# A change to a kernel

A Trainium2 kernel in raw Bass. Each change is traced through the code before it is run; then its result is given, and at the end why.

## The inputs

From the reference program:

~~~python
kernel_name = 'mk_seq_postln_d1_jaxref_r8_56b916'
_drawn_inputs = setup_inputs
def setup_inputs(seed: int=0):
    np.random.seed(seed)
    _w = jnp.asarray
    def _L0_attn_setup():
        import jax, jax.numpy as jnp
        import numpy as np
        D_MODEL = 256
        N_QUERY = 4
        N_HEAD = 8
        D_HEAD = D_MODEL // (N_QUERY * N_HEAD)
        D_KV = D_HEAD * N_HEAD
        BATCH, SEQ = (2, 256)
        key = jax.random.key(seed)
        ks = jax.random.split(key, 5)
        w_scale = 1.0 / np.sqrt(D_MODEL).astype(np.float32)
        x = jax.random.normal(ks[0], (BATCH, SEQ, D_MODEL), jnp.float32)
        Wq = jax.random.normal(ks[1], (D_MODEL, D_MODEL), jnp.float32) * w_scale
        Wk = jax.random.normal(ks[2], (D_KV, D_MODEL), jnp.float32) * w_scale
        Wv = jax.random.normal(ks[3], (D_KV, D_MODEL), jnp.float32) * w_scale
        memory = jax.random.normal(ks[4], (D_KV, D_KV), jnp.float32) * 0.02
        memory_norm = jnp.ones((D_KV, 1), jnp.float32)
        memory_weight = jnp.ones((1,), jnp.float32)
        return dict(x=x, Wq=Wq, Wk=Wk, Wv=Wv, memory=memory, memory_norm=memory_norm, memory_weight=memory_weight)
    _L0_attn_in = _L0_attn_setup()
    def _L0_ffn_setup():
        import jax, jax.numpy as jnp
        import numpy as np
        D_MODEL = 256
        D_EXPERT = 1024
        EPS = 1e-08
        def ternary_quant(w):
            scale = jnp.mean(jnp.abs(w)) + EPS
            q = jnp.clip(jnp.round(w / scale), -1.0, 1.0) * scale
            return w + jax.lax.stop_gradient(q - w)
        key = jax.random.key(seed)
        k_x, k_up, k_gate, k_down = jax.random.split(key, 4)
        std_in = 1.0 / np.sqrt(D_MODEL)
        std_exp = 1.0 / np.sqrt(D_EXPERT)
        return {'x': jax.random.normal(k_x, (4, 256, D_MODEL), dtype=jnp.float32), 'W_up': jax.random.normal(k_up, (D_EXPERT, D_MODEL), dtype=jnp.float32) * std_in, 'W_gate': jax.random.normal(k_gate, (D_EXPERT, D_MODEL), dtype=jnp.float32) * std_in, 'W_down': jax.random.normal(k_down, (D_MODEL, D_EXPERT), dtype=jnp.float32) * std_exp}
    _L0_ffn_in = _L0_ffn_setup()
    _d = {'L0_attn_x': _L0_attn_in['x'], 'L0_attn_Wq': _L0_attn_in['Wq'], 'L0_attn_Wk': _L0_attn_in['Wk'], 'L0_attn_Wv': _L0_attn_in['Wv'], 'L0_attn_memory': _L0_attn_in['memory'], 'L0_attn_memory_norm': _L0_attn_in['memory_norm'], 'L0_attn_memory_weight': _L0_attn_in['memory_weight'], 'L0_ffn_W_up': _L0_ffn_in['W_up'], 'L0_ffn_W_gate': _L0_ffn_in['W_gate'], 'L0_ffn_W_down': _L0_ffn_in['W_down']}
    _x0 = _d['L0_attn_x']
    _d['L0_attn_x'] = jax.random.normal(jax.random.fold_in(jax.random.key(seed), 1), (2, 1024, 256), dtype=_x0.dtype)
    del _x0
    return _d
def setup_inputs(seed=0):
    import zlib
    import numpy as np
    out = dict(_drawn_inputs(seed))
    spreads = {'L0_attn_memory_norm': (1.0, 0.2)}
    factors = {}
    for name, (base, spread) in spreads.items():
        noise = np.random.default_rng([zlib.crc32(name.encode()), seed]).standard_normal(out[name].shape)
        drawn = base * np.exp(spread * noise) if base else spread * noise
        out[name] = jnp.asarray(drawn.astype(out[name].dtype))
    for name, factor in factors.items():
        out[name] = (out[name] * factor).astype(out[name].dtype)
    return out
~~~

## The kernel

This version passes the check below. Parts that the changes do not touch are left out, as marked.

~~~python
from contextlib import ExitStack
import concourse.bass as bass
from concourse import mybir
F32 = mybir.dt.float32
BF16 = mybir.dt.bfloat16
FP16 = mybir.dt.float16
ALU = mybir.AluOpType
ACT = mybir.ActivationFunctionType
AX = mybir.AxisListType
P = 128
BATCH, SEQ, DM = 2, 1024, 256
NQ, NH, DH = 4, 8, 8
DKV = NH * DH
DE = 1024
SCALE = float(1.0 / (DH ** 0.5))
LN_EPS = 1e-5
Q_EPS = 1e-8
PIECES = 3
HALF = 512
CHUNKS = BATCH * SEQ // HALF
TPC = HALF // P
KC = DM // P
PROD_ROWS = PIECES * PIECES * DH
MAX_ROW = 96
ROWS = MAX_ROW + PIECES
TB = SEQ // P
HG = 4
ITERS = (SEQ // HALF) * NQ
QUADS = 4 * ITERS
TILES = TB * HG
PAIRS = HG * TPC
PSLOTS = 16
VW = 32
ER = DE // P
CONSTS = 9
FINE = 2.0 ** -11
def attention_ffn_kernel(nc, x, Wq, Wk, Wv, memory, memory_norm, memory_weight, W_up, W_gate, W_down, out):
    with ExitStack() as ctx:
        def sb(name, shape, dt=F32):
            return ctx.enter_context(nc.sbuf_tensor(name, shape, dt))
        def sem(name):
            return ctx.enter_context(nc.semaphore(name))
        xr = sb("xr", [P, BATCH * SEQ // P, DM])
# ... lines 44 to 49 left out
        identf = sb("identf", [P, P])
# ... lines 51 to 57 left out
        w1 = sb("w1", [P, 4])
        wraw = sb("wraw", [P, 3, DM])
        WT = sb("WT", [P, KC, 3 * P])
        memd = sb("memd", [P, 130])
        pcs = [sb(f"pcs{j}", [P, PIECES, HALF], BF16) for j in range(3)]
        rest = [sb(f"rest{j}", [P, HALF]) for j in range(3)]
        elu_e = [sb(f"elu_e{j}", [P, HALF]) for j in range(2)]
        sig = [sb(f"sig{j}", [P, HALF]) for j in range(2)]
        amem = sb("amem", [P, 2, DM])
        rmem = sb("rmem", [P, 2, 4])
        xT = prob[:, 0:4, :].rearrange("p (k c) s -> p k c s", k=KC)
        fraw = sb("fraw", [P, ER * DM])
        tern = sb("tern", [P, 3, ER * DM], BF16)
        tneg = sb("tneg", [P, ER * DM], BF16)
        wsum = sb("wsum", [P, 3])
# ... lines 73 to 86 left out
        coarse = sb("coarse", [P, 1])
        zc = fraw[:, 0:KC * HALF].rearrange("p (k s) -> p k s", k=KC)
        ps = ctx.enter_context(nc.psum_tensor("ps", [P, 8, HALF], F32))
        DOWN_BANKS = (4, 7)
        ACC, MISC_SLOT, SEL0 = 7, 12, 64
        MISC = 4 + MISC_SLOT % 3
        def slot_of(t):
            return t + (t >= MISC_SLOT)
        qd = nc.dram_tensor("q_pieces", (PIECES, BATCH, ITERS, DKV, HALF), BF16, kind="Internal").ap()
        kd = nc.dram_tensor("k_pieces", (PIECES, BATCH, DKV, SEQ), BF16, kind="Internal").ap()
        x_in = [sem(f"x_in{c}") for c in range(CHUNKS)]
        zero_rows = sem("zero_rows")
        memd_zero, w_in, mem_in, mw_in = sem("memd_zero"), sem("w_in"), sem("mem_in"), sem("mw_in")
        ident_ready, const_ready = sem("ident_ready"), sem("const_ready")
        wt_ready, wt_copied = sem("wt_ready"), sem("wt_copied")
        xt_ready, xt_copied = sem("xt_ready"), sem("xt_copied")
        proj_ready, hi_done, v_done = sem("proj_ready"), sem("hi_done"), sem("v_done")
        rest_done, mid_done, lo_done = sem("rest_done"), sem("mid_done"), sem("lo_done")
        neg_done, exp_done, em_done, sig_done = sem("neg_done"), sem("exp_done"), sem("em_done"), sem("sig_done")
        pc_out = [sem(f"pc_out{j}") for j in range(3)]
        mem_ready, mem_scaled, xr_done = sem("mem_ready"), sem("mem_scaled"), sem("xr_done")
        w_step, rm_step = sem("w_step"), sem("rm_step")
        kop_in = [sem(f"kop_in{b}") for b in range(BATCH)]
# ... lines 110 to 113 left out
        score_b, prob_done, pv_done = sem("score_b"), sem("prob_done"), sem("pv_done")
        acc_saved, sel_ready, rden_done, sel_used = sem("acc_saved"), sem("sel_ready"), sem("rden_done"), sem("sel_used")
        f_in, fsum_done, fsum_all, fscale_step = sem("f_in"), sem("fsum_done"), sem("fsum_all"), sem("fscale_step")
# ... lines 117 to 119 left out
        z_done, zt_ready, zhi_done, zrest_done, zp_done = sem("z_done"), sem("zt_ready"), sem("zhi_done"), sem("zrest_done"), sem("zp_done")
# ... lines 121 to 125 left out
        f_dram = [W_up.rearrange("(p r) d -> p (r d)", r=ER), W_gate.rearrange("(p r) d -> p (r d)", r=ER),
                  W_down.rearrange("(c p) e -> p c e", p=P)]
        def fraw_to(w):
            return fraw[:, :].rearrange("p (c e) -> p c e", c=KC) if w == 2 else fraw[:, :]
        def at(i, c, k):
            return i + (c + k) // 4, (c + k) % 4
        def is_last(i):
            return isinstance(i, int) and i == ITERS - 1
        def chunk(g):
            b, hs = g % 2, g // 2
            return b, hs, slice(TB * b + TPC * hs, TB * b + TPC * (hs + 1))
        def zbank(g, kc):
            return (2 if g == 0 else 5) + kc
        def is_first(i, c):
            return isinstance(i, int) and 4 * i + c == 0
        def exists(i, c, k):
            return not isinstance(i, int) or 4 * i + c + k < QUADS
        def all_quads(eng, quad):
# ... lines 144 to 152 left out
        def _(sp):
# ... lines 154 to 163 left out
            def load_qop(i, c):
                b, hg = c // 2, c % 2
                for a in range(PIECES):
                    src = qd[a, b, i, hg * HG * DH:(hg + 1) * HG * DH, :].rearrange("(h d) s -> d h s", d=DH)
                    for k in range(PIECES):
                        r = DH * (PIECES * a + k)
                        sp.dma_start(qop[r:r + DH, c, :, :], src).then_inc(qop_in[c], 16)
            for ch in range(CHUNKS):
                b, hs = ch // 2, ch % 2
                for j in range(3):
# ... lines 174 to 177 left out
                    else:
                        dst = kd[:, b, :, hs * HALF:(hs + 1) * HALF].rearrange("a f s -> f a s")
                        sp.dma_start(dst, pcs[2][0:DKV, :, :]).then_inc(pc_out[j], 16)
                if ch == 0:
                    sp.wait_ge(zero_rows, 2)
                    sp.wait_ge(pc_out[0], 16)
                    load_qop(0, 0)
                    load_qop(0, 1)
                if ch == 2:
                    sp.wait_ge(pc_out[0], 16 * 3)
                    load_qop(0, 2)
                if hs == 1:
                    sp.wait_ge(pc_out[2], 16 * (ch + 1))
                    for k in range(PIECES):
                        src = kd[k, b].rearrange("(h d) t -> d h t", d=DH)
                        for a in range(PIECES):
                            r = DH * (PIECES * a + k)
                            sp.dma_start(kop[r:r + DH, b, :, :], src).then_inc(kop_in[b], 16)
            for j in range(2):
                sp.wait_ge(pc_out[j], 16 * CHUNKS)
            def move_max(i, c):
                sp.wait_ge(mt_copied, 4 * i + c + 1)
                for a in range(PIECES):
                    sp.dma_start(qop[MAX_ROW + a:MAX_ROW + a + 1, c, :, :].rearrange("o h s -> o (h s)"),
                                 mrow[PAIRS * a:PAIRS * (a + 1), c % 2, :]).then_inc(mrow_in[c], 16)
            def quad(i, c):
                if exists(i, c, 3):
                    sp.wait_ge(score_b, TILES * (4 * i + c))
                    load_qop(*at(i, c, 3))
                if exists(i, c, 1):
                    move_max(*at(i, c, 1))
# ... lines 209 to 217 left out
        def _(pool):
# ... lines 219 to 236 left out
            def add_mem(ch):
                for st in range(TPC):
                    n = TPC * ch + st
                    pool.wait_ge(mem_scaled, n + 1)
                    pool.tensor_tensor(xr[:, n, :], xr[:, n, :], amem[:, n % 2, :], ALU.add).then_inc(xr_done, 1)
            for ch in range(CHUNKS):
                for j in range(3):
                    np_ = P if j < 2 else DKV
                    pool.wait_ge(mid_done, 3 * ch + j + 1)
                    pool.tensor_tensor(pcs[j][0:np_, 2, :], rest[j][0:np_, :], pcs[j][0:np_, 1, :], ALU.subtract).then_inc(lo_done, 1)
                for j in range(2):
                    pool.wait_ge(exp_done, 2 * ch + j + 1)
                    pool.tensor_scalar(elu_e[j][:, :], elu_e[j][:, :], -1.0, None, ALU.add).then_inc(em_done, 1)
                if ch:
                    add_mem(ch - 1)
            add_mem(CHUNKS - 1)
            def split_max(i, c):
                q = 4 * i + c
                if not (isinstance(i, int) and q < 2):
                    pool.wait_ge(mt_ready, q - 1)
                pool.wait_ge(max_done, PAIRS * (q + 1))
                m, pc = mx[:, c % 2, :], mpc[:, c % 2, :]
                pool.tensor_tensor(pc[:, 0:PAIRS], m, zeros[:, :], ALU.add).then_inc(split_step, 1)
                pool.wait_ge(split_step, 4 * q + 1)
                pool.tensor_tensor(mrest[:, :], m, pc[:, 0:PAIRS], ALU.subtract).then_inc(split_step, 1)
# ... lines 262 to 273 left out
            def quad(i, c):
                if exists(i, c, 1):
                    split_max(*at(i, c, 1))
                if isinstance(i, int) and i == 0 and c > 0:
                    if c == 1:
                        pool.wait_ge(fscale_step, 3)
                    ternary(c - 1)
# ... lines 281 to 300 left out
        def _(act):
            act.dma_start(fraw_to(0), f_dram[0]).then_inc(f_in, 16)
            for kc in range(KC):
                act.wait_ge(wt_ready, kc + 1)
                nc.scalar.activation(WT[:, kc, :], ps[:, kc, 0:3 * P], ACT.Copy).then_inc(wt_copied, 1)
            for ch in range(CHUNKS):
                b, hs = ch // 2, ch % 2
                for kc in range(KC):
                    act.wait_ge(xt_ready, KC * ch + kc + 1)
                    if ch >= 2:
                        act.wait_ge(proj_ready, 4 * (ch - 1))
                    nc.scalar.activation(xT[:, kc, ch % 2, :], ps[:, kc, :], ACT.Copy).then_inc(xt_copied, 1)
                for j in range(3):
                    np_ = P if j < 2 else DKV
                    act.wait_ge(proj_ready, 4 * ch + j + 1)
                    if ch:
                        act.wait_ge(pc_out[j], 16 * ch)
                    nc.scalar.activation(pcs[j][0:np_, 0, :], ps[0:np_, 2 + j, :], ACT.Copy).then_inc(hi_done, 1)
                for j in range(3):
                    np_ = P if j < 2 else DKV
                    act.wait_ge(rest_done, 3 * ch + j + 1)
                    nc.scalar.activation(pcs[j][0:np_, 1, :], rest[j][0:np_, :], ACT.Copy).then_inc(mid_done, 1)
                    if j < 2:
                        if ch:
                            act.wait_ge(sig_done, 2 * (ch - 1) + j + 1)
                        nc.scalar.activation(elu_e[j][:, :], ps[:, 2 + j, :], ACT.Relu, scale=-1.0).then_inc(neg_done, 1)
                act.wait_ge(proj_ready, 4 * ch + 4)
                act.wait_ge(const_ready, CONSTS)
                nc.scalar.activation(vop[:, b, hs * TPC:(hs + 1) * TPC, :, 0:DH],
                                     ps[:, 5, 0:TPC * DKV].rearrange("p (t h d) -> p t h d", t=TPC, h=NH),
                                     ACT.Copy).then_inc(v_done, 1)
                for j in range(2):
                    act.wait_ge(neg_done, 2 * ch + j + 1)
                    nc.scalar.activation(elu_e[j][:, :], elu_e[j][:, :], ACT.Exp, scale=-1.0).then_inc(exp_done, 1)
                if ch == 0:
                    act.wait_ge(mw_in, 16)
                    nc.scalar.activation(w1[:, 1:2], w1[:, 0:1], ACT.Exp, scale=-1.0).then_inc(w_step, 1)
            for w in range(3):
                act.wait_ge(f_in, 16 * (w + 1))
                nc.scalar.activation(tern[:, w, :], fraw[:, :], ACT.Abs, accum_out=wsum[:, w:w + 1]).then_inc(fsum_done, 1)
                act.wait_ge(fsum_done, w + 1)
                if w < 2:
                    act.dma_start(fraw_to(w + 1), f_dram[w + 1]).then_inc(f_in, 16)
            act.dma_start(fraw_to(0), f_dram[0]).then_inc(f_in2, 16)
            def high_pieces(g):
                for kc in range(KC):
                    act.wait_ge(zt_ready, KC * g + kc + 1)
                    if g >= 2:
                        act.wait_ge(gate_ready, ER * (g - 1))
                    nc.scalar.activation(zp[:, g % 2, 0, kc, :], ps[:, zbank(g, kc), :], ACT.Copy).then_inc(zhi_done, 1)
            def save_acc(i, c):
# ... lines 352 to 384 left out
        def _(dve):
# ... lines 386 to 388 left out
            def memory_weight_sigmoid():
                dve.wait_ge(w_step, 1)
                v.tensor_scalar(w1[:, 1:2], w1[:, 1:2], 1.0, None, ALU.add).then_inc(w_step, 1)
                dve.wait_ge(w_step, 2)
                v.reciprocal(w1[:, 2:3], w1[:, 1:2]).then_inc(w_step, 1)
                dve.wait_ge(w_step, 3)
                v.tensor_scalar(w1[:, 3:4], w1[:, 2:3], -1.0, 1.0, ALU.mult, ALU.add).then_inc(w_step, 1)
            def scale_mem(ch):
                for st in range(TPC):
                    n = TPC * ch + st
                    num = ps[:, 6 + n % 2, 0:260].rearrange("p (f c) -> p f c", f=2)
                    dve.wait_ge(mem_ready, n + 1)
                    rm = rmem[:, n % 2, :].rearrange("p (f m) -> p f m", f=2)
                    v.reciprocal(rm, num[:, :, P:P + 2]).then_inc(rm_step, 1)
                    dve.wait_ge(rm_step, 2 * n + 1)
                    v.tensor_scalar(rmem[:, n % 2, :], rmem[:, n % 2, :], w1[:, 2:3], None, ALU.mult).then_inc(rm_step, 1)
                    dve.wait_ge(rm_step, 2 * n + 2)
                    if n >= 2:
                        dve.wait_ge(xr_done, n - 1)
                    v.tensor_tensor(amem[:, n % 2, :].rearrange("p (f m k) -> p f m k", f=2, m=2),
                                    num[:, :, 0:P].rearrange("p f (m k) -> p f m k", m=2),
                                    rm.unsqueeze(3).broadcast_to([P, 2, 2, DKV]), ALU.mult).then_inc(mem_scaled, 1)
            for ch in range(CHUNKS):
                for j in range(3):
                    np_ = P if j < 2 else DKV
                    dve.wait_ge(hi_done, 3 * ch + j + 1)
                    if ch:
                        dve.wait_ge(lo_done, 3 * (ch - 1) + j + 1)
                    v.tensor_tensor(rest[j][0:np_, :], ps[0:np_, 2 + j, :], pcs[j][0:np_, 0, :], ALU.subtract).then_inc(rest_done, 1)
                if ch == 1:
                    memory_weight_sigmoid()
                if ch:
                    scale_mem(ch - 1)
                for j in range(2):
                    dve.wait_ge(em_done, 2 * ch + j + 1)
                    v.scalar_tensor_tensor(out=sig[j][:, :], in0=ps[:, 2 + j, :], scalar=0.0, in1=elu_e[j][:, :],
                                           op0=ALU.max, op1=ALU.add).then_inc(sig_done, 1)
            scale_mem(CHUNKS - 1)
            def take_max(i, c, pairs):
                q = 4 * i + c
                for p in pairs:
                    dve.wait_ge(score_a, PAIRS * q + p + 1)
                    if p == 0 and not (isinstance(i, int) and q < 2):
                        dve.wait_ge(split_step, 4 * (q - 1))
                    v.tensor_reduce(mx[:, c % 2, p:p + 1], ps[:, 2 * (p % 2):2 * (p % 2) + 2, :],
                                    AX.XY, ALU.max, negate=True).then_inc(max_done, 1)
            def copy_mt(i, c):
                q = 4 * i + c
                dve.wait_ge(mt_ready, q + 1)
                if not (isinstance(i, int) and q < 2):
                    if isinstance(i, int) and i == 0:
                        dve.wait_ge(mrow_in[(c - 2) % 4], 16 * PIECES)
                    elif c >= 2:
                        dve.wait_ge(mrow_in[c - 2], 16 * PIECES * (i + 1))
                    else:
                        dve.wait_ge(mrow_in[c + 2], 16 * PIECES * i)
                v.tensor_copy(mrow[:, c % 2, :], ps[0:PIECES * PAIRS, MISC, 0:P // 2].bitcast(BF16)).then_inc(mt_copied, 1)
            def normalize(i, c):
                q = 4 * i + c
                sel = ps[:, MISC, SEL0:SEL0 + TPC * HG * 9].rearrange("p (t h w) -> p t h w", t=TPC, h=HG)
                dve.wait_ge(sel_ready, q + 1)
                v.reciprocal(rden[:, :, :], sel[:, :, :, DH]).then_inc(rden_done, 1)
                dve.wait_ge(rden_done, q + 1)
                v.tensor_tensor(attn[:, i, c // 2, :, HG * DH * (c % 2):HG * DH * (c % 2 + 1)].rearrange("p t (h d) -> p t h d", h=HG),
                                sel[:, :, :, 0:DH], rden[:, :, :].unsqueeze(3).broadcast_to([P, TPC, HG, DH]),
                                ALU.mult).then_inc(sel_used, 1)
            def quad(i, c):
                has_max = exists(i, c, 2)
                if has_max:
                    take_max(*at(i, c, 2), range(0, 6))
                if exists(i, c, 1):
                    copy_mt(*at(i, c, 1))
                if not is_first(i, c):
                    normalize(*at(i, c, -1))
                if has_max:
                    take_max(*at(i, c, 2), range(6, PAIRS))
                if is_last(i) and c == 2:
                    copy_weights(0, 4)
                    norm_attention(0)
                    norm_attention(1)
                if is_last(i) and c == 3:
                    copy_weights(4, 2)
                    rest_pieces(0)
                    norm_attention(2)
# ... lines 473 to 522 left out
            def norm_out(g):
                b, _, tiles = chunk(g)
                dve.wait_ge(y2_done, 2 * (g + 1))
                if g >= 2:
                    dve.wait_ge(out_done[b], 16)
                layer_norm(CHUNKS + g, xr[:, tiles, :], yout[:, b, :, :], yout_done)
            take_max(0, 0, range(PAIRS))
            take_max(0, 1, range(0, 4))
            copy_mt(0, 0)
            take_max(0, 1, range(4, PAIRS))
            dve.wait_ge(fsum_all, 1)
            v.tensor_scalar(wscale[:, :, 0], ps[:, MISC, 0:3], 1.0 / (DE * DM), Q_EPS, ALU.mult, ALU.add).then_inc(fscale_step, 1)
            dve.wait_ge(fscale_step, 1)
            v.tensor_scalar(wscale[:, :, 1], wscale[:, :, 0], 0.5, None, ALU.mult).then_inc(fscale_step, 1)
            v.tensor_scalar(wscale[:, :, 2], wscale[:, :, 0], -0.5, None, ALU.mult).then_inc(fscale_step, 1)
            all_quads(dve, quad)
            make_hidden(0)
# ... lines 540 to 550 left out
        def _(pe):
            pe.wait_ge(ident_ready, 2)
            pe.wait_ge(w_in, 48)
            for kc in range(KC):
                for f in range(3):
                    last = pe.transpose(ps[:, kc, P * f:P * (f + 1)], wraw[:, f, P * kc:P * (kc + 1)], identf[:, :])
                last.then_inc(wt_ready, 1)
            def read_memory(ch):
                pe.wait_ge(mem_in, 64)
                pe.wait_ge(sig_done, 2 * ch + 2)
                for st in range(TPC):
                    n = TPC * ch + st
                    if n >= 2:
                        pe.wait_ge(mem_scaled, n - 1)
                    for f in range(2):
                        last = pe.matmul(ps[:, 6 + n % 2, 130 * f:130 * (f + 1)], sig[f][:, P * st:P * (st + 1)],
                                         memd[:, :], start=True, stop=True)
                    last.then_inc(mem_ready, 1)
            for ch in range(CHUNKS):
                pe.wait_ge(x_in[ch], 16)
                for kc in range(KC):
                    if ch == 0:
                        pe.wait_ge(wt_copied, kc + 1)
                    else:
                        pe.wait_ge(xt_copied, KC * (ch - 1) + kc + 1)
                    for st in range(TPC):
                        last = pe.transpose(ps[:, kc, P * st:P * (st + 1)], xr[:, TPC * ch + st, P * kc:P * (kc + 1)], identf[:, :])
                    last.then_inc(xt_ready, 1)
                pe.wait_ge(xt_copied, KC * (ch + 1))
                for j in range(3):
                    np_ = P if j < 2 else DKV
                    if ch and j < 2:
                        pe.wait_ge(sig_done, 2 * (ch - 1) + j + 1)
                    elif ch:
                        pe.wait_ge(rest_done, 3 * ch)
                    for kc in range(KC):
                        last = pe.matmul(ps[0:np_, 2 + j, :], WT[:, kc, P * j:P * j + np_], xT[:, kc, ch % 2, :],
                                         start=(kc == 0), stop=(kc == KC - 1))
                    last.then_inc(proj_ready, 1)
                if ch:
                    pe.wait_ge(v_done, ch)
                for st in range(TPC):
                    for kc in range(KC):
                        last = pe.matmul(ps[:, 5, DKV * st:DKV * (st + 1)], xT[:, kc, ch % 2, P * st:P * (st + 1)],
                                         WT[:, kc, 2 * P + DKV:3 * P], start=(kc == 0), stop=(kc == KC - 1))
                last.then_inc(proj_ready, 1)
                if ch:
                    read_memory(ch - 1)
            read_memory(CHUNKS - 1)
            def max_scores(i, c, pairs):
                q, b, hg = 4 * i + c, c // 2, c % 2
                for p in pairs:
                    j, st = p // TPC, p % TPC
                    if p == 0:
                        pe.wait_ge(qop_in[c], 16 * PIECES * PIECES * (i + 1))
                    if not (is_first(i, c) and p < 2):
                        pe.wait_ge(max_done, PAIRS * q + p - 1)
                    for half in range(2):
                        last = pe.matmul(ps[:, 2 * (p % 2) + half, :], qop[0:MAX_ROW, c, j, P * st:P * (st + 1)],
                                         kop[0:MAX_ROW, b, HG * hg + j, HALF * half:HALF * (half + 1)], start=True, stop=True)
                    last.then_inc(score_a, 1)
            def turn_max(i, c):
                q = 4 * i + c
                pe.wait_ge(split_step, 4 * (q + 1))
                pe.transpose(ps[:, MISC, 0:P // 2].bitcast(BF16), mpc[:, c % 2, :], identb[:, :]).then_inc(mt_ready, 1)
# ... lines 616 to 620 left out
            def scores(i, c, t):
                q, b, hg, tb, j = 4 * i + c, c // 2, c % 2, t // HG, t % HG
                if t == 0:
                    pe.wait_ge(mrow_in[c], 16 * PIECES * (i + 1))
                before = slot_of(t) - 3
                if before == MISC_SLOT:
                    misc_read(i, c)
                elif before >= 0 or not is_first(i, c):
                    pe.wait_ge(prob_done, TILES * q + before + 1 - (before > MISC_SLOT))
                pe.matmul(ps[:, 4 + slot_of(t) % 3, :], kop[0:ROWS, b, HG * hg + j, P * tb:P * (tb + 1)],
                          qop[0:ROWS, c, j, :], start=True, stop=True).then_inc(score_b, 1)
# ... lines 632 to 648 left out
            def quad(i, c):
                for tb in range(TB):
                    if HG * tb == MISC_SLOT:
                        pe.wait_ge(prob_done, TILES * (4 * i + c) + MISC_SLOT - 2)
                        if not is_first(i, c):
                            select(*at(i, c, -1))
                        if exists(i, c, 1):
                            turn_max(*at(i, c, 1))
                    scores(i, c, HG * tb)
                    if exists(i, c, 2):
                        max_scores(*at(i, c, 2), [2 * tb])
                    scores(i, c, HG * tb + 1)
                    scores(i, c, HG * tb + 2)
                    if exists(i, c, 2):
                        max_scores(*at(i, c, 2), [2 * tb + 1])
                    scores(i, c, HG * tb + 3)
                    if is_last(i) and c == 2 and tb in (1, 3):
                        turn_up_gate(tb // 2)
                    if is_last(i) and c == 3 and tb == 1:
                        turn_down()
                    if is_last(i) and c == 3 and tb == 2:
                        turn_rows(0)
                    if tb:
                        times_v(i, c, tb - 1)
                    elif not is_first(i, c):
                        times_v(*at(i, c, -1), TB - 1)
            def turn_up_gate(w):
                pe.wait_ge(tern_step, 9)
                pe.wait_ge(max_done, PAIRS * QUADS)
                for kc in range(KC):
                    for r in range(ER):
                        last = pe.transpose(ps[:, KC * w + kc, :].bitcast(BF16)[:, P * r:P * (r + 1)],
                                            tern[:, w, DM * r + P * kc:DM * r + P * (kc + 1)], identb[:, :])
                    last.then_inc(tt_ready, 1)
# ... lines 683 to 717 left out
            def down(g):
# ... lines 719 to 724 left out
                for st in range(TPC):
# ... lines 726 to 728 left out
                                         start=(r == 0), stop=(r == ER - 1))
                    if st % 2:
                        last.then_inc(down_ready, 1)
            pe.wait_ge(xt_copied, KC * CHUNKS)
            pe.wait_ge(sig_done, 2 * CHUNKS)
            pe.wait_ge(rest_done, 3 * CHUNKS)
            pe.wait_ge(v_done, CHUNKS)
            pe.wait_ge(mem_scaled, TPC * CHUNKS)
            pe.wait_ge(kop_in[0], 16 * PIECES * PIECES)
            pe.wait_ge(const_ready, CONSTS)
            max_scores(0, 0, range(PAIRS))
            max_scores(0, 1, range(0, 4))
            turn_max(0, 0)
            max_scores(0, 1, range(4, PAIRS))
            pe.wait_ge(fsum_done, 3)
            pe.wait_ge(mt_copied, 1)
            pe.matmul(ps[:, MISC, 0:3], ones[:, :], wsum[:, :], start=True, stop=True).then_inc(fsum_all, 1)
            pe.wait_ge(fscale_step, 1)
            pe.wait_ge(kop_in[1], 16 * PIECES * PIECES)
            all_quads(pe, quad)
            times_v(ITERS - 1, 3, TB - 1)
            pe.wait_ge(prob_done, TILES * QUADS)
            up_gate(0)
            select(ITERS - 1, 3)
# ... lines 753 to 758 left out
_INS = ["L0_attn_x", "L0_attn_Wq", "L0_attn_Wk", "L0_attn_Wv", "L0_attn_memory", "L0_attn_memory_norm",
        "L0_attn_memory_weight", "L0_ffn_W_up", "L0_ffn_W_gate", "L0_ffn_W_down"]
def kernel(**inputs):
# ... lines 762 to 767 left out
    for name in _INS:
        a = _np.ascontiguousarray(inputs[name])
        arrays[f"in_{name}"] = a
        args.append(nc.dram_tensor(f"in_{name}", a.shape, _mybir.dt.from_np(a.dtype), kind="ExternalInput").ap())
    args.append(nc.dram_tensor("out_0", (2, 1024, 256), _mybir.dt.float32, kind="ExternalOutput").ap())
# ... lines 773 to 776 left out
~~~

## The check

Each version is built for the chip and then run in the instruction-level simulator with its race detector on. The run must end, and the outputs must be finite and agree with the reference within bounds. A version can fail by a data race, a semaphore race, a deadlock, NaN or inf, wrong values, a read of memory that it has not written, or a refusal by the build. The simulator fills memory that was never written with NaN and refuses most reads of bytes that still belong to an earlier tile.

## Change 1, to the kernel above

~~~diff
--- before.py
+++ after.py
@@ -88,8 +88,14 @@
         zc = fraw[:, 0:KC * HALF].rearrange("p (k s) -> p k s", k=KC)
         ps = ctx.enter_context(nc.psum_tensor("ps", [P, 8, HALF], F32))
         DOWN_BANKS = (4, 7)
-        ACC, MISC_SLOT, SEL0 = 7, 12, 64
+        ACC, MISC_SLOT, SEL0 = 7, 20, 64
         MISC = 4 + MISC_SLOT % 3
+        def x_bank(ch, kc):
+            return kc if ch < 2 else 4 + kc
+        def proj_bank(ch, j):
+            return ((2, 3, 4, 5), (6, 7, 4, 5), (6, 7, 5, 4), (6, 7, 5, 4))[ch][j]
+        def mem_bank(ch, st):
+            return st % 2 if ch < 2 else 4 + st % 2
         def slot_of(t):
             return t + (t >= MISC_SLOT)
         qd = nc.dram_tensor("q_pieces", (PIECES, BATCH, ITERS, DKV, HALF), BF16, kind="Internal").ap()
@@ -182,7 +188,6 @@
                     sp.wait_ge(zero_rows, 2)
                     sp.wait_ge(pc_out[0], 16)
                     load_qop(0, 0)
-                    load_qop(0, 1)
                 if ch == 2:
                     sp.wait_ge(pc_out[0], 16 * 3)
                     load_qop(0, 2)
@@ -193,6 +198,8 @@
                         for a in range(PIECES):
                             r = DH * (PIECES * a + k)
                             sp.dma_start(kop[r:r + DH, b, :, :], src).then_inc(kop_in[b], 16)
+                if ch == 1:
+                    load_qop(0, 1)
             for j in range(2):
                 sp.wait_ge(pc_out[j], 16 * CHUNKS)
             def move_max(i, c):
@@ -202,7 +209,8 @@
                                  mrow[PAIRS * a:PAIRS * (a + 1), c % 2, :]).then_inc(mrow_in[c], 16)
             def quad(i, c):
                 if exists(i, c, 3):
-                    sp.wait_ge(score_b, TILES * (4 * i + c))
+                    if not is_first(i, c):
+                        sp.wait_ge(score_b, TILES * (4 * i + c))
                     load_qop(*at(i, c, 3))
                 if exists(i, c, 1):
                     move_max(*at(i, c, 1))
@@ -244,12 +252,11 @@
                     np_ = P if j < 2 else DKV
                     pool.wait_ge(mid_done, 3 * ch + j + 1)
                     pool.tensor_tensor(pcs[j][0:np_, 2, :], rest[j][0:np_, :], pcs[j][0:np_, 1, :], ALU.subtract).then_inc(lo_done, 1)
-                for j in range(2):
-                    pool.wait_ge(exp_done, 2 * ch + j + 1)
-                    pool.tensor_scalar(elu_e[j][:, :], elu_e[j][:, :], -1.0, None, ALU.add).then_inc(em_done, 1)
-                if ch:
-                    add_mem(ch - 1)
-            add_mem(CHUNKS - 1)
+                if ch == 1:
+                    add_mem(0)
+                    add_mem(1)
+                if ch > 1:
+                    add_mem(ch)
             def split_max(i, c):
                 q = 4 * i + c
                 if not (isinstance(i, int) and q < 2):
@@ -303,44 +310,52 @@
             for kc in range(KC):
                 act.wait_ge(wt_ready, kc + 1)
                 nc.scalar.activation(WT[:, kc, :], ps[:, kc, 0:3 * P], ACT.Copy).then_inc(wt_copied, 1)
-            for ch in range(CHUNKS):
-                b, hs = ch // 2, ch % 2
+            def copy_x(ch):
                 for kc in range(KC):
                     act.wait_ge(xt_ready, KC * ch + kc + 1)
                     if ch >= 2:
                         act.wait_ge(proj_ready, 4 * (ch - 1))
-                    nc.scalar.activation(xT[:, kc, ch % 2, :], ps[:, kc, :], ACT.Copy).then_inc(xt_copied, 1)
+                    nc.scalar.activation(xT[:, kc, ch % 2, :], ps[:, x_bank(ch, kc), :], ACT.Copy).then_inc(xt_copied, 1)
+            def sum_weight(w):
+                act.wait_ge(f_in, 16 * (w + 1))
+                nc.scalar.activation(tern[:, w, :], fraw[:, :], ACT.Abs, accum_out=wsum[:, w:w + 1]).then_inc(fsum_done, 1)
+                act.wait_ge(fsum_done, w + 1)
+                if w < 2:
+                    act.dma_start(fraw_to(w + 1), f_dram[w + 1]).then_inc(f_in, 16)
+            copy_x(0)
+            for ch in range(CHUNKS):
+                b, hs = ch // 2, ch % 2
                 for j in range(3):
                     np_ = P if j < 2 else DKV
                     act.wait_ge(proj_ready, 4 * ch + j + 1)
                     if ch:
                         act.wait_ge(pc_out[j], 16 * ch)
-                    nc.scalar.activation(pcs[j][0:np_, 0, :], ps[0:np_, 2 + j, :], ACT.Copy).then_inc(hi_done, 1)
+                    nc.scalar.activation(pcs[j][0:np_, 0, :], ps[0:np_, proj_bank(ch, j), :], ACT.Copy).then_inc(hi_done, 1)
+                if ch == 0:
+                    copy_x(1)
                 for j in range(3):
                     np_ = P if j < 2 else DKV
                     act.wait_ge(rest_done, 3 * ch + j + 1)
                     nc.scalar.activation(pcs[j][0:np_, 1, :], rest[j][0:np_, :], ACT.Copy).then_inc(mid_done, 1)
-                    if j < 2:
-                        if ch:
-                            act.wait_ge(sig_done, 2 * (ch - 1) + j + 1)
-                        nc.scalar.activation(elu_e[j][:, :], ps[:, 2 + j, :], ACT.Relu, scale=-1.0).then_inc(neg_done, 1)
                 act.wait_ge(proj_ready, 4 * ch + 4)
                 act.wait_ge(const_ready, CONSTS)
                 nc.scalar.activation(vop[:, b, hs * TPC:(hs + 1) * TPC, :, 0:DH],
-                                     ps[:, 5, 0:TPC * DKV].rearrange("p (t h d) -> p t h d", t=TPC, h=NH),
+                                     ps[:, proj_bank(ch, 3), 0:TPC * DKV].rearrange("p (t h d) -> p t h d", t=TPC, h=NH),
                                      ACT.Copy).then_inc(v_done, 1)
+                for j in range(2):
+                    if ch:
+                        act.wait_ge(sig_done, 2 * (ch - 1) + j + 1)
+                    nc.scalar.activation(elu_e[j][:, :], ps[:, proj_bank(ch, j), :], ACT.Relu, scale=-1.0).then_inc(neg_done, 1)
                 for j in range(2):
                     act.wait_ge(neg_done, 2 * ch + j + 1)
                     nc.scalar.activation(elu_e[j][:, :], elu_e[j][:, :], ACT.Exp, scale=-1.0).then_inc(exp_done, 1)
                 if ch == 0:
                     act.wait_ge(mw_in, 16)
                     nc.scalar.activation(w1[:, 1:2], w1[:, 0:1], ACT.Exp, scale=-1.0).then_inc(w_step, 1)
-            for w in range(3):
-                act.wait_ge(f_in, 16 * (w + 1))
-                nc.scalar.activation(tern[:, w, :], fraw[:, :], ACT.Abs, accum_out=wsum[:, w:w + 1]).then_inc(fsum_done, 1)
-                act.wait_ge(fsum_done, w + 1)
-                if w < 2:
-                    act.dma_start(fraw_to(w + 1), f_dram[w + 1]).then_inc(f_in, 16)
+                if ch:
+                    sum_weight(ch - 1)
+                if ch in (1, 2):
+                    copy_x(ch + 1)
             act.dma_start(fraw_to(0), f_dram[0]).then_inc(f_in2, 16)
             def high_pieces(g):
                 for kc in range(KC):
@@ -393,37 +408,34 @@
                 v.reciprocal(w1[:, 2:3], w1[:, 1:2]).then_inc(w_step, 1)
                 dve.wait_ge(w_step, 3)
                 v.tensor_scalar(w1[:, 3:4], w1[:, 2:3], -1.0, 1.0, ALU.mult, ALU.add).then_inc(w_step, 1)
-            def scale_mem(ch):
-                for st in range(TPC):
-                    n = TPC * ch + st
-                    num = ps[:, 6 + n % 2, 0:260].rearrange("p (f c) -> p f c", f=2)
-                    dve.wait_ge(mem_ready, n + 1)
-                    rm = rmem[:, n % 2, :].rearrange("p (f m) -> p f m", f=2)
-                    v.reciprocal(rm, num[:, :, P:P + 2]).then_inc(rm_step, 1)
-                    dve.wait_ge(rm_step, 2 * n + 1)
-                    v.tensor_scalar(rmem[:, n % 2, :], rmem[:, n % 2, :], w1[:, 2:3], None, ALU.mult).then_inc(rm_step, 1)
-                    dve.wait_ge(rm_step, 2 * n + 2)
-                    if n >= 2:
-                        dve.wait_ge(xr_done, n - 1)
-                    v.tensor_tensor(amem[:, n % 2, :].rearrange("p (f m k) -> p f m k", f=2, m=2),
-                                    num[:, :, 0:P].rearrange("p f (m k) -> p f m k", m=2),
-                                    rm.unsqueeze(3).broadcast_to([P, 2, 2, DKV]), ALU.mult).then_inc(mem_scaled, 1)
-            for ch in range(CHUNKS):
-                for j in range(3):
-                    np_ = P if j < 2 else DKV
-                    dve.wait_ge(hi_done, 3 * ch + j + 1)
-                    if ch:
-                        dve.wait_ge(lo_done, 3 * (ch - 1) + j + 1)
-                    v.tensor_tensor(rest[j][0:np_, :], ps[0:np_, 2 + j, :], pcs[j][0:np_, 0, :], ALU.subtract).then_inc(rest_done, 1)
-                if ch == 1:
-                    memory_weight_sigmoid()
+            def scale_mem(ch, st):
+                n = TPC * ch + st
+                num = ps[:, mem_bank(ch, st), 0:260].rearrange("p (f c) -> p f c", f=2)
+                dve.wait_ge(mem_ready, n + 1)
+                rm = rmem[:, n % 2, :].rearrange("p (f m) -> p f m", f=2)
+                v.reciprocal(rm, num[:, :, P:P + 2]).then_inc(rm_step, 1)
+                dve.wait_ge(rm_step, 2 * n + 1)
+                v.tensor_scalar(rmem[:, n % 2, :], rmem[:, n % 2, :], w1[:, 2:3], None, ALU.mult).then_inc(rm_step, 1)
+                dve.wait_ge(rm_step, 2 * n + 2)
+                if n >= 2:
+                    dve.wait_ge(xr_done, n - 1)
+                v.tensor_tensor(amem[:, n % 2, :].rearrange("p (f m k) -> p f m k", f=2, m=2),
+                                num[:, :, 0:P].rearrange("p f (m k) -> p f m k", m=2),
+                                rm.unsqueeze(3).broadcast_to([P, 2, 2, DKV]), ALU.mult).then_inc(mem_scaled, 1)
+            def take_rest(ch, j):
+                np_ = P if j < 2 else DKV
+                dve.wait_ge(hi_done, 3 * ch + j + 1)
                 if ch:
-                    scale_mem(ch - 1)
+                    dve.wait_ge(lo_done, 3 * (ch - 1) + j + 1)
+                v.tensor_tensor(rest[j][0:np_, :], ps[0:np_, proj_bank(ch, j), :], pcs[j][0:np_, 0, :], ALU.subtract).then_inc(rest_done, 1)
+            def elu(ch):
+                for j in range(2):
+                    dve.wait_ge(exp_done, 2 * ch + j + 1)
+                    v.tensor_scalar(elu_e[j][:, :], elu_e[j][:, :], -1.0, None, ALU.add).then_inc(em_done, 1)
                 for j in range(2):
                     dve.wait_ge(em_done, 2 * ch + j + 1)
-                    v.scalar_tensor_tensor(out=sig[j][:, :], in0=ps[:, 2 + j, :], scalar=0.0, in1=elu_e[j][:, :],
+                    v.scalar_tensor_tensor(out=sig[j][:, :], in0=ps[:, proj_bank(ch, j), :], scalar=0.0, in1=elu_e[j][:, :],
                                            op0=ALU.max, op1=ALU.add).then_inc(sig_done, 1)
-            scale_mem(CHUNKS - 1)
             def take_max(i, c, pairs):
                 q = 4 * i + c
                 for p in pairs:
@@ -453,15 +465,17 @@
                                 sel[:, :, :, 0:DH], rden[:, :, :].unsqueeze(3).broadcast_to([P, TPC, HG, DH]),
                                 ALU.mult).then_inc(sel_used, 1)
             def quad(i, c):
-                has_max = exists(i, c, 2)
-                if has_max:
-                    take_max(*at(i, c, 2), range(0, 6))
+                split = MISC_SLOT // 2 - HG * TPC // 2
+                if exists(i, c, 1):
+                    take_max(*at(i, c, 1), range(PAIRS // 2, PAIRS))
+                if exists(i, c, 2):
+                    take_max(*at(i, c, 2), range(0, split))
                 if exists(i, c, 1):
                     copy_mt(*at(i, c, 1))
                 if not is_first(i, c):
                     normalize(*at(i, c, -1))
-                if has_max:
-                    take_max(*at(i, c, 2), range(6, PAIRS))
+                if exists(i, c, 2):
+                    take_max(*at(i, c, 2), range(split, PAIRS // 2))
                 if is_last(i) and c == 2:
                     copy_weights(0, 4)
                     norm_attention(0)
@@ -526,10 +540,36 @@
                 if g >= 2:
                     dve.wait_ge(out_done[b], 16)
                 layer_norm(CHUNKS + g, xr[:, tiles, :], yout[:, b, :, :], yout_done)
-            take_max(0, 0, range(PAIRS))
-            take_max(0, 1, range(0, 4))
+            for j in range(3):
+                take_rest(0, j)
+            elu(0)
+            for j in range(3):
+                take_rest(1, j)
+            memory_weight_sigmoid()
+            for st in range(TPC):
+                scale_mem(0, st)
+            elu(1)
+            for st in range(TPC):
+                scale_mem(1, st)
+            for j in range(3):
+                take_rest(2, j)
+            take_max(0, 0, range(0, 5))
+            elu(2)
+            take_max(0, 0, range(5, 6))
+            for st in range(TPC):
+                take_max(0, 0, [6 + st])
+                scale_mem(2, st)
+            take_max(0, 0, range(10, 13))
+            for j in range(3):
+                take_max(0, 0, [13 + j])
+                take_rest(3, j)
+            take_max(0, 1, range(0, 3))
+            elu(3)
+            take_max(0, 1, [3])
+            for st in range(TPC):
+                take_max(0, 1, [4 + st])
+                scale_mem(3, st)
             copy_mt(0, 0)
-            take_max(0, 1, range(4, PAIRS))
             dve.wait_ge(fsum_all, 1)
             v.tensor_scalar(wscale[:, :, 0], ps[:, MISC, 0:3], 1.0 / (DE * DM), Q_EPS, ALU.mult, ALU.add).then_inc(fscale_step, 1)
             dve.wait_ge(fscale_step, 1)
@@ -555,54 +595,65 @@
                 for f in range(3):
                     last = pe.transpose(ps[:, kc, P * f:P * (f + 1)], wraw[:, f, P * kc:P * (kc + 1)], identf[:, :])
                 last.then_inc(wt_ready, 1)
-            def read_memory(ch):
-                pe.wait_ge(mem_in, 64)
-                pe.wait_ge(sig_done, 2 * ch + 2)
+            def read_memory(ch, st):
+                n = TPC * ch + st
+                if st == 0:
+                    pe.wait_ge(mem_in, 64)
+                    pe.wait_ge(sig_done, 2 * ch + 2)
+                if n == 2 * TPC:
+                    pe.wait_ge(rest_done, 3 * ch + 3)
+                    pe.wait_ge(v_done, ch + 1)
+                elif n == 3 * TPC:
+                    pe.wait_ge(rest_done, 3 * ch + 3)
+                    pe.wait_ge(v_done, ch + 1)
+                elif n >= 2:
+                    pe.wait_ge(mem_scaled, n - 1)
+                for f in range(2):
+                    last = pe.matmul(ps[:, mem_bank(ch, st), 130 * f:130 * (f + 1)], sig[f][:, P * st:P * (st + 1)],
+                                     memd[:, :], start=True, stop=True)
+                last.then_inc(mem_ready, 1)
+            def turn_x(ch, kc):
+                pe.wait_ge(x_in[ch], 16)
+                if ch == 0:
+                    pe.wait_ge(wt_copied, kc + 1)
+                elif ch == 1:
+                    pe.wait_ge(xt_copied, kc + 1)
+                elif ch == 2:
+                    pe.wait_ge(rest_done, 3 * ch)
+                    pe.wait_ge(v_done, ch)
+                else:
+                    pe.wait_ge(mem_scaled, TPC * ch)
                 for st in range(TPC):
-                    n = TPC * ch + st
-                    if n >= 2:
-                        pe.wait_ge(mem_scaled, n - 1)
-                    for f in range(2):
-                        last = pe.matmul(ps[:, 6 + n % 2, 130 * f:130 * (f + 1)], sig[f][:, P * st:P * (st + 1)],
-                                         memd[:, :], start=True, stop=True)
-                    last.then_inc(mem_ready, 1)
-            for ch in range(CHUNKS):
-                pe.wait_ge(x_in[ch], 16)
+                    last = pe.transpose(ps[:, x_bank(ch, kc), P * st:P * (st + 1)], xr[:, TPC * ch + st, P * kc:P * (kc + 1)], identf[:, :])
+                last.then_inc(xt_ready, 1)
+            def project(ch, j):
+                np_ = P if j < 2 else DKV
+                if j == 0:
+                    pe.wait_ge(xt_copied, KC * (ch + 1))
+                if j < 2 and ch >= 2:
+                    pe.wait_ge(sig_done, 2 * (ch - 1) + j + 1)
+                if j == 2 and ch == 1:
+                    pe.wait_ge(rest_done, 3)
                 for kc in range(KC):
-                    if ch == 0:
-                        pe.wait_ge(wt_copied, kc + 1)
-                    else:
-                        pe.wait_ge(xt_copied, KC * (ch - 1) + kc + 1)
-                    for st in range(TPC):
-                        last = pe.transpose(ps[:, kc, P * st:P * (st + 1)], xr[:, TPC * ch + st, P * kc:P * (kc + 1)], identf[:, :])
-                    last.then_inc(xt_ready, 1)
-                pe.wait_ge(xt_copied, KC * (ch + 1))
-                for j in range(3):
-                    np_ = P if j < 2 else DKV
-                    if ch and j < 2:
-                        pe.wait_ge(sig_done, 2 * (ch - 1) + j + 1)
-                    elif ch:
-                        pe.wait_ge(rest_done, 3 * ch)
-                    for kc in range(KC):
-                        last = pe.matmul(ps[0:np_, 2 + j, :], WT[:, kc, P * j:P * j + np_], xT[:, kc, ch % 2, :],
-                                         start=(kc == 0), stop=(kc == KC - 1))
-                    last.then_inc(proj_ready, 1)
-                if ch:
-                    pe.wait_ge(v_done, ch)
+                    last = pe.matmul(ps[0:np_, proj_bank(ch, j), :], WT[:, kc, P * j:P * j + np_], xT[:, kc, ch % 2, :],
+                                     start=(kc == 0), stop=(kc == KC - 1))
+                last.then_inc(proj_ready, 1)
+            def project_v(ch):
+                if ch == 1:
+                    pe.wait_ge(v_done, 1)
                 for st in range(TPC):
                     for kc in range(KC):
-                        last = pe.matmul(ps[:, 5, DKV * st:DKV * (st + 1)], xT[:, kc, ch % 2, P * st:P * (st + 1)],
+                        last = pe.matmul(ps[:, proj_bank(ch, 3), DKV * st:DKV * (st + 1)], xT[:, kc, ch % 2, P * st:P * (st + 1)],
                                          WT[:, kc, 2 * P + DKV:3 * P], start=(kc == 0), stop=(kc == KC - 1))
                 last.then_inc(proj_ready, 1)
-                if ch:
-                    read_memory(ch - 1)
-            read_memory(CHUNKS - 1)
             def max_scores(i, c, pairs):
                 q, b, hg = 4 * i + c, c // 2, c % 2
                 for p in pairs:
                     j, st = p // TPC, p % TPC
                     if p == 0:
                         pe.wait_ge(qop_in[c], 16 * PIECES * PIECES * (i + 1))
+                        if isinstance(i, int) and i == 0 and c % 2 == 0:
+                            pe.wait_ge(kop_in[b], 16 * PIECES * PIECES)
                     if not (is_first(i, c) and p < 2):
                         pe.wait_ge(max_done, PAIRS * q + p - 1)
                     for half in range(2):
@@ -654,16 +705,17 @@
                             select(*at(i, c, -1))
                         if exists(i, c, 1):
                             turn_max(*at(i, c, 1))
+                    ahead, first = (1, PAIRS // 2 + 2 * tb) if tb < TB // 2 else (2, 2 * tb - TB)
                     scores(i, c, HG * tb)
-                    if exists(i, c, 2):
-                        max_scores(*at(i, c, 2), [2 * tb])
+                    if exists(i, c, ahead):
+                        max_scores(*at(i, c, ahead), [first])
                     scores(i, c, HG * tb + 1)
                     scores(i, c, HG * tb + 2)
-                    if exists(i, c, 2):
-                        max_scores(*at(i, c, 2), [2 * tb + 1])
+                    if exists(i, c, ahead):
+                        max_scores(*at(i, c, ahead), [first + 1])
                     scores(i, c, HG * tb + 3)
-                    if is_last(i) and c == 2 and tb in (1, 3):
-                        turn_up_gate(tb // 2)
+                    if is_last(i) and c == 2 and tb in (4, 6):
+                        turn_up_gate(tb // 2 - 2)
                     if is_last(i) and c == 3 and tb == 1:
                         turn_down()
                     if is_last(i) and c == 3 and tb == 2:
@@ -729,22 +781,45 @@
                                          start=(r == 0), stop=(r == ER - 1))
                     if st % 2:
                         last.then_inc(down_ready, 1)
-            pe.wait_ge(xt_copied, KC * CHUNKS)
-            pe.wait_ge(sig_done, 2 * CHUNKS)
-            pe.wait_ge(rest_done, 3 * CHUNKS)
-            pe.wait_ge(v_done, CHUNKS)
+            for ch in range(2):
+                for kc in range(KC):
+                    turn_x(ch, kc)
+                for j in range(3):
+                    project(ch, j)
+                project_v(ch)
+            for st in range(TPC):
+                read_memory(0, st)
+            for kc in range(KC):
+                turn_x(2, kc)
+            for st in range(TPC):
+                read_memory(1, st)
+            for j in range(3):
+                project(2, j)
+            project_v(2)
+            pe.wait_ge(mem_scaled, 2 * TPC)
+            max_scores(0, 0, range(0, 6))
+            for st in range(TPC):
+                max_scores(0, 0, [6 + st])
+                read_memory(2, st)
+            for kc in range(KC):
+                max_scores(0, 0, [10 + kc])
+                turn_x(3, kc)
+            for j in range(3):
+                max_scores(0, 0, [12 + j])
+                project(3, j)
+            max_scores(0, 0, [15])
+            project_v(3)
+            max_scores(0, 1, range(0, 4))
+            for st in range(TPC):
+                max_scores(0, 1, [4 + st])
+                read_memory(3, st)
             pe.wait_ge(mem_scaled, TPC * CHUNKS)
-            pe.wait_ge(kop_in[0], 16 * PIECES * PIECES)
             pe.wait_ge(const_ready, CONSTS)
-            max_scores(0, 0, range(PAIRS))
-            max_scores(0, 1, range(0, 4))
             turn_max(0, 0)
-            max_scores(0, 1, range(4, PAIRS))
             pe.wait_ge(fsum_done, 3)
             pe.wait_ge(mt_copied, 1)
             pe.matmul(ps[:, MISC, 0:3], ones[:, :], wsum[:, :], start=True, stop=True).then_inc(fsum_all, 1)
             pe.wait_ge(fscale_step, 1)
-            pe.wait_ge(kop_in[1], 16 * PIECES * PIECES)
             all_quads(pe, quad)
             times_v(ITERS - 1, 3, TB - 1)
             pe.wait_ge(prob_done, TILES * QUADS)
~~~

### Trace

**1. Hunks in order.**
- Constants: MISC_SLOT 12→20, so MISC = 4+20%3 = bank 6 (was 4). New `x_bank`, `proj_bank` and `mem_bank`.
- SP: `load_qop(0, 1)` moves behind the kop loads of ch 1, and the first quad's score_b wait goes.
- Pool: loses the -1 on `elu_e`; `add_mem` calls are regrouped.
- ACT: `copy_x` and `sum_weight` become functions and interleave; Relu moves behind the v copy; banks come from the tables.
- DVE: `scale_mem` per tile, `take_rest`, `elu` (now with the -1), `take_max` split by halves, new prologue order.
- PE: `read_memory`, `turn_x`, `project` and `project_v` per piece with new waits; a kop_in wait in `max_scores`; quad lookahead (1, 8+2tb) or (2, 2tb-8); turn_up_gate at tb 4 and 6; new prologue.

**2. Score slots.** Tiles 0..19 keep slots 0..19, and tiles 20..31 take 21..32. Slot 20 is bank 6, whose preceding slot 17 is tile 17. The wait `MISC_SLOT - 2` gives 18 probs, tiles 0..17. Tile 22 has slot 23, before = 20, so `misc_read` runs. Tile 23 has before = 21, and 21+1-1 = 21 probs, which includes tile 20. The total is 33 slots, divisible by 3, so the next quad's before = -3 maps to the correct bank. `HG * tb == MISC_SLOT` holds at tb = 5. The numbers agree.

**3. Removed SP wait.** Is qop guarded at the first quad? The deleted wait there was `score_b >= 0`, which never blocked. Slot 3 has had no earlier use, and pc_out is waited in full before. Closed.

**4. PE chunks 0 and 1.** turn_x(0) writes banks 0,1 after wt_copied 1,2. project(0) takes 2,3,4, and v takes 5, all first uses. turn_x(1) reuses 0,1, since xt_copied 2 was already needed. project(1) takes unused 6,7, then 4 after `rest_done, 3`; v takes 5 after v_done 1. ACT calls `copy_x(1)` after hi of ch 0, which needs only proj_ready 3, so xt_copied 4 arrives. No cycle.

**5. read_memory(0) and (1).** Banks 0,1 were freed by xt_copied 4, waited in project(1,0). n=2 waits mem_scaled 1, the reader of bank 0; n=7 waits 6. Can sig be overwritten early? DVE runs all `scale_mem(0, st)` before `elu(1)`, and each waits mem_ready, so the reads have completed. The same holds for ch 1 before elu(2).

**6. Chunk 2.** turn_x(2) writes 4,5 after rest_done 6 and v_done 2, which cover j=2 in bank 4 and v in bank 5. project(2) writes 6,7 after sig_done 3,4, with Relu before Exp before sig. Then j=2 uses 5 and v uses 4, both released by xt_copied 6. xT slot 0: `copy_x(2)` waits proj_ready 4. Good.

**7. max_scores interleave.** Banks 0..3 need mem_scaled 8, waited, and bank 2,3's last reader is sig of ch 0, behind sig_done 2. p=5 waits max_done 4; DVE takes 0..4, then elu(2), then 5. p=6 waits 5. read_memory(2,0) (n=8) waits sig_done 6, rest_done 9 and v_done 3, which releases banks 4 and 5. n=9's wait is mem_scaled 8, adequate after n=8. n=10 waits 9, reached after take 6. turn_x(3,0) waits mem_scaled 12: DVE needs score 9, already issued.
project(3,0) needs xt_copied 8 and sig_done 5. p=14 waits max_done 13; take_rest(3,0) follows take 13 and needs only project(3,0). p=15 waits 14, after take_rest(3,0) but before take_rest(3,1). No cycle.

**8. Quad 1 prologue.** (0,1) p=4 waits 19 = 16+3, and DVE takes 0..2 before elu(3). n=12 waits sig_done 8, rest_done 12 and v_done 4. p=6 waits 21, i.e. take 4; p=7 waits 22. DVE's scale_mem(3,0) follows take 4 and PE has issued n=12. Both stop at pair 7. turn_max(0,0) uses bank 6 after mem_scaled 16; sig_done 8 finished its old contents.

**9. Moved const_ready.** Are rows 72..95 and ones written before the early max_scores? Every qop/kop load is issued after SP's `zero_rows, 2`. PE waits qop_in and kop_in. Also v_done follows ACT's `const_ready, CONSTS`, and PE waited v_done 2 before any score. Ordered transitively.

**10. elu on DVE.** `elu_e` is rewritten after exp_done and read after em_done, so the same-engine dependency has a semaphore. SBUF in place is legal. Relu on ACT waits sig_done of the previous chunk. No Pool wait on em_done remains printed.

**11. Pool add_mem.** DVE scale_mem(0,2) waits xr_done 1, produced after lo of ch 1, which needs take_rest(1), already earlier on DVE. At n=8 xr_done 7 comes from add_mem(1), before lo of ch 2. At n=14 xr_done 13 comes from add_mem(3), after lo of ch 3, whose take_rest precedes it. Order works. Each xr tile is modified only after mem_scaled, past its transposes.

**12. ACT weights.** sum_weight(0..2) still sees f_in 16,32,48, one DMA outstanding at a time, and the next overwrite waits fsum_done. ACT blocked on a weight delays only copy_x; those DMAs depend on nothing in PE.

**13. Steady quad q.** PE tb 0..3 emits q+1 pairs 8..15; tb 4.. emits q+2 pairs 0..7. DVE takes q+1 8..15, then split = 10-8 = 2 pairs of q+2, then copy_mt and normalize, then 2..7. At tb 5 turn_max precedes pair 2, whose wait is pair 0. misc_read at tile 22 needs copy_mt and normalize, which need only earlier PE work. take_max p=0 for q+2 waits split_step 4(q+1), split of q. kop_in[1]: max_scores(0,2) at p=0 waits it before b=1 is read.

**14. Last iteration.** At c=2, q+2 does not exist; q+1 finishes at tb 3. turn_up_gate at tb 4 waits `max_done, PAIRS * QUADS`, reachable since DVE takes those first. copy_weights still follows.

**15. Bank 6 in the tail.** `select(ITERS-1, 3)` now writes bank 6, and zbank(1) is 5,6. Could turn_rows(1) overwrite selections before normalize reads them? Formerly MISC 4 overlapped DOWN_BANKS instead. Waits inside turn_rows, up_gate, down and lines 753-758 are left out, so this cannot be settled. PSUM collisions are an error that the Trainium skill's "PSUM — Partial Sum Buffer" describes, so this is a genuine residual risk.

**16. Forecast.** Every printed wait closes. The riskiest printed access is read_memory(2,0) into bank 4, closed by `pe.wait_ge(v_done, ch + 1)`. The only open item is bank 6 in the hidden tail, where a missing wait would be a data race. A pass is expected.

Verdict before the run: it passes the check (chance of passing: 69 in 100).

### Result

The version failed with a data race.

~~~text
PsumBankConflict: PSUM bank conflict (core 0): DVE READ(ps) and the earlier PE WRITE(ps) both use PSUM bank 6, partitions 0-31, and nothing orders them: the earlier instruction is PE instruction #3487 and engine DVE is only synchronized with PE instructions through #3479.
Prior Instruction I-6740 :  PE Matmult out=[dt.float32@ps_set+3456:[[4096, 128], [1, 128]]] in=[dt.float32@identf_set:[[128, 128], [1, 128]], dt.float32@xr_set+2944:[[4096, 128], [1, 128]]] start_tensor_calc=True stop_tensor_calc=True is_transpose=True tile_size=(128, 128) tile_position=(0, 0)  update:S[zt_ready]++1
Current Instruction I-3491 : DVE Reciprocal wait:S[sel_ready]>=32 out=[dt.float32@rden_set:[[16, 128], [1, 16]]] in=[dt.float32@ps_set+3144:[[4096, 128], [9, 16]]]  update:S[rden_done]++1
~~~

## Trying a fix

Step 15 found this. PE #3487, the `zt_ready` transpose from tile 11, writes bank 6, `zbank(1, 1)`; the DVE reciprocal for `sel_ready` 32 reads bank 6, now MISC. PE must wait for `sel_used` 32 after the last select; moving z to bank 4 would meet `DOWN_BANKS`.

~~~diff
--- before.py
+++ after.py
@@ -826,4 +826,5 @@
             up_gate(0)
             select(ITERS - 1, 3)
+            pe.wait_ge(sel_used, QUADS)
             for g in range(CHUNKS):
                 if g + 1 < CHUNKS:
~~~

The 32nd `sel_used` follows both DVE reads of the selections, so later transposes into bank 6 are ordered. The new risk is a deadlock, but at the reciprocal DVE is synchronized only through PE #3479, so nothing before it likely needs a later PE instruction. The count is one per `normalize`, 32 in all. A second conflict in the left-out tail over bank 6 remains possible, but a pass is likely. Chance of passing: 88 in 100.

The patched version passed the check.

The run confirms that one wait for the 32nd `sel_used` orders the row transposes behind both reads of the selections, and that the feared deadlock does not occur; the patched version was not run on a chip. The patch cures the fault. The PE instructions behind the last `select` now wait for the last `normalize`, also those that touch other banks. The last `normalize` call and the body of `turn_rows` are in left-out lines, so the place of the wait and the absence of a deadlock rest on the message and on the run, not on printed code. The change's bank for `MISC` stays.

## Why change 1 failed

The rule is in the message and in the Trainium skill's "PSUM — Partial Sum Buffer": two engines on one bank and quadrant need an order. A chip would be at risk. The page calls this `PSUM_COLLISION`, with wrong reads, and the transposes at columns 0 to 255 could also overwrite the selections in columns 64 to 207. Before the change `MISC` was bank 4, apart from the z banks 5 and 6.

The trace in hindsight. Step 15 reached the fault: "Could turn_rows(1) overwrite selections before normalize reads them?" It then left the question as a residual risk, and step 16 forecast a pass. What it did not weigh is that the change moves `MISC` onto a z bank while its diff touches neither `zbank` nor any wait in the tail for the selections. In the kernel before, banks 5 and 6 held scores, whose reads the printed `pe.wait_ge(prob_done, TILES * QUADS)` covers. Nothing printed there required the row transposes to wait for `sel_used`, so a wait that happened to cover the selections was unlikely.

The recounted waits and banks of steps 2 to 8 hold, with one exception in step 7. There, pair 15 waits for `max_done` 14, which `take_max` of pair 13 reaches before `take_rest(3,0)`, not after it; the conclusion that there is no cycle stands. Step 12 is too narrow where it says that a late weight delays only `copy_x`: every ACT instruction behind `sum_weight` waits too, such as the pieces of the next chunk. Since the weight DMAs need nothing from PE, this makes no cycle. The trace named no second fault, and the patched version showed none.

To carry over. When a change moves a shared PSUM slot to another bank, list every other user of the new bank, the tail included. Where the diff adds no wait for a later writer there, treat the old waits as covering only the bank's old contents until a line shows otherwise.
